# Linear-attention layers, gated linear attention and switch-routed expert rows

A Trainium2 kernel in raw Bass, and a series of changes to it. Each change is traced through the code, then its result is given.

The kernel embeds token ids, runs four layers of head-wise linear attention and feed-forward, then a gated linear attention stage and a router that picks one of 16 experts per token. A loop of PAIRS trips handles two streams, each a tile of four 128-token sequences with four PSUM banks of its own, and stream 1 runs four stages behind stream 0. Pool gathers embedding rows and scatters routed rows into slots_dram by indirect DMA; a second loop of eight trips reads each expert's 1280 slots back, normalises, transposes and multiplies them, and scatters the results into out. The five engines run separate instruction streams, and order comes from semaphores raised by completing instructions and awaited at counts that grow with the trip number.

## The inputs

The reference program's inputs, by name, type and shape:

~~~text
x: int32 [128, 128]
L0_tok_emb: float32 [8000, 128]
L0_tok_pos_enc: float32 [1026, 128]
L0_tok_Wq: float32 [4, 128, 128]
L0_tok_bq: float32 [4, 128]
L0_tok_Wk: float32 [4, 128, 128]
L0_tok_bk: float32 [4, 128]
L0_tok_Wv: float32 [4, 128, 128]
L0_tok_bv: float32 [4, 128]
L0_tok_Wo: float32 [4, 128, 128]
L0_tok_bo: float32 [4, 128]
L0_tok_ln1_g: float32 [4, 128]
L0_tok_ln1_b: float32 [4, 128]
L0_tok_W1: float32 [4, 128, 512]
L0_tok_b1: float32 [4, 512]
L0_tok_W2: float32 [4, 512, 128]
L0_tok_b2: float32 [4, 128]
L0_tok_ln2_g: float32 [4, 128]
L0_tok_ln2_b: float32 [4, 128]
L0_attn_Wq: float32 [128, 64]
L0_attn_Wk: float32 [128, 64]
L0_attn_Wv: float32 [128, 128]
L0_attn_Wg: float32 [128, 128]
L0_attn_Wgk1: float32 [128, 16]
L0_attn_Wgk2: float32 [16, 64]
L0_attn_bgk2: float32 [64]
L0_attn_Wo: float32 [128, 128]
L0_ffn_switch_w: float32 [16, 128]
L0_ffn_switch_b: float32 [16]
L0_ffn_expert_w: float32 [16, 128, 128]
L0_ffn_expert_b: float32 [16, 128]
~~~

## The kernel

This version passes the check below. Parts that the changes do not touch are left out, as marked.

~~~python
from contextlib import ExitStack
import concourse.bass as bass
from concourse import mybir
F32 = mybir.dt.float32
BF16 = mybir.dt.bfloat16
I32 = mybir.dt.int32
U32 = mybir.dt.uint32
ALU = mybir.AluOpType
ACT = mybir.ActivationFunctionType
AX_X = mybir.AxisListType.X
P = 128
D = 128
LAYERS = 4
HEAD = 16
DFF = 512
FB = DFF // P
S = 128
SEQS = 4
TILE = SEQS * S
STREAMS = 2
GH = 4
GK = 16
GV = 32
HALF = S // 2
E = 16
ROW = D + 4
CHUNKS = 10
SLOTS = CHUNKS * P
FAR = 1.0e6
LAG = 4
VEC = ["bq", "bk", "bv", "bo", "ln1_g", "ln1_b", "b2", "ln2_g", "ln2_b", "b1_0", "b1_1", "b1_2", "b1_3"]
NV = len(VEC)
STAGES = ["embed"]
# ... lines 34 to 36 left out
def stage_order():
    for i in range(len(STAGES) + LAG):
        if i < len(STAGES):
            yield 0, STAGES[i]
        if i >= LAG:
            yield 1, STAGES[i - LAG]
def build(nc, tok, emb, pos, wq, wk, wv, wo, w1, w2, vec, gq, gk, gv, gg, gk1_t, gk2, gb, go, go_t, sw, sb, ew, eb, out):
    VOCAB = emb.shape[0]
    B = tok.shape[1] - STREAMS * SEQS
    N = B * S
    TILES = B // SEQS
    PAIRS = TILES // STREAMS
    CAP = int(1.2 * N / E)
    assert CAP <= SLOTS and E * SLOTS < FAR and N < FAR
    with ExitStack() as ctx:
        def sbuf(name, shape, dt=F32):
            return ctx.enter_context(nc.sbuf_tensor(name, shape, dt))
        def sem(name):
            return ctx.enter_context(nc.semaphore(name))
        slots_dram = nc.dram_tensor("slot_rows", (E * SLOTS, ROW), F32, kind="Internal").ap()
# ... lines 57 to 108 left out
        def per_stream(name, shape, dt=F32):
            return [sbuf(f"{name}{s}", shape, dt) for s in range(STREAMS)]
# ... lines 111 to 152 left out
        banks = [[ctx.enter_context(nc.psum_tensor(f"bank{s}{i}", [P, 512], F32)) for i in range(4)]
# ... lines 154 to 163 left out
        def each(name):
            return [sem(f"{name}{s}") for s in range(STREAMS)]
# ... lines 166 to 204 left out
        f_xT = sem("f_xT")
        f_y = sem("f_y")
        f_o = sem("f_o")
        f_id = sem("f_id")
        f_out = [sem("f_out0"), sem("f_out1")]
        pool_step = sem("pool_step")
        rank_i = sbuf("rank_i", [P, SEQS, E], I32)
        token_i = sbuf("token_i", [P, SEQS], I32)
        prep_v = sem("prep_v")
        row_free = each("row_free")
        plain_free = each("plain_free")
        f_free = [sem("f_free0"), sem("f_free1")]
        r_before = sem("r_before")
        r_slot = each("r_slot")
        void_col = sbuf("void_col", [P, 1])
        tile_start = [sbuf(f"tile_start{s}", [P, 1]) for s in range(STREAMS)]
        R_BEF = STREAMS * SEQS + 1
        ftr = banks[0]
        fyb = banks[1]
        xfT = [t[0], u[0], cx[0], sq[0]]
        zero_col = sbuf("zero_col", [P, 1])
# ... lines 226 to 229 left out
        NG_ACT = 13
        NG_DVE = 11
        NG_POOL = 2
        R_ACT = 8
        R_DVE = 19
        WLOADS = 24
        block = ctx.enter_context(nc.Block())
        PER_Y = 2 * LAYERS + 1
        def slot_rows(e):
            return slots_dram[bass.ds(e * SLOTS, SLOTS), :].rearrange("(p c) r -> p c r", p=P)
        alone = {e: sem(f"alone_{e}") for e in ("pool", "dve")}
        def wait_alone(eng, s, value):
            eng.wait_ge(s, value)
            eng.sem_inc(alone["pool" if eng.engine == nc.gpsimd.engine else "dve"], 1)
        @block.sync
        def _(sp):
            loads = [
                (vecs[:], vec), (posT[:], pos), (wqs[:], wq.rearrange("l i o -> i l o")),
                (wks[:], wk.rearrange("l i o -> i l o")), (wvs[:], wv.rearrange("l i o -> i l o")),
                (wos[:], wo.rearrange("l i o -> i l o")), (w1s[:], w1.rearrange("l i o -> i l o")),
                (w2s[:], w2.rearrange("l (j i) o -> i l j o", i=P)),
                (gvs[:], gv), (ggs[:], gg), (gk1s[:], gk1_t), (gos[:], go), (sws[:], sw), (ews[:], ew),
                (ebs[:], eb), (sbs[:], sb.partition_broadcast(P)), (goT[:], go_t),
            ]
            with nc.allow_non_contiguous_dma("small operands, once"):
                pads = [(gqs, gq), (gks, gk), (gk2s, gk2)]
                sp.wait_ge(const2, 1)
                for dst, src in loads:
                    sp.dma_start(dst, src).then_inc(load_w, 16)
                for dst, src in pads:
                    sp.dma_start(dst[:].rearrange("p (h c) -> p h c", h=GH)[:, :, 0:GK],
                                 src.rearrange("p (h c) -> p h c", h=GH)).then_inc(load_w, 16)
                for h in range(GH):
                    sp.dma_start(gbs[32 * h:32 * h + GK, :], gb[h * GK:(h + 1) * GK, :]).then_inc(load_w, 16)
                for c in range(E * CHUNKS // 10):
                    sp.dma_start(slots_dram[c * SLOTS:(c + 1) * SLOTS, :].rearrange("(p c) r -> p c r", p=P),
                                 void_row[:].unsqueeze(1).to_broadcast([P, CHUNKS, ROW])).then_inc(void_out, 16)
            for s in range(STREAMS):
                with nc.allow_non_contiguous_dma("token ids of a tile"):
                    sp.dma_start(ids[s][:], tok[:, s * SEQS:(s + 1) * SEQS]).then_inc(ids_in[s], 16)
            def store_plain(it, s):
                sp.wait_ge(r_act[s], it * R_ACT + R_ACT)
                sp.dma_start(out_tile(it, s), plain[s][:]).then_inc(plain_out[s], 16)
            def out_tile(it, s):
                return out[bass.ds(it * (STREAMS * TILE) + s * TILE, TILE), :].rearrange("(q p) d -> p q d", p=P)
            with sp.Fori(0, PAIRS) as it:
                for s in range(STREAMS):
                    sp.wait_ge(idx_done[s], it + 1)
                    with nc.allow_non_contiguous_dma("token ids of a tile"):
                        sp.dma_start(ids[s][:], tok[:, bass.ds(it * (STREAMS * SEQS) + (STREAMS + s) * SEQS, SEQS)]) \
                            .then_inc(ids_in[s], 16)
                for s in range(STREAMS):
                    store_plain(it, s)
                for s in range(STREAMS):
                    sp.wait_ge(row_out[s], it * (16 * SEQS) + 16 * SEQS)
                    sp.sem_inc(row_free[s], 1)
                    sp.wait_ge(plain_out[s], it * 16 + 16)
                    sp.sem_inc(plain_free[s], 1)
            for s in range(STREAMS):
                sp.wait_ge(plain_out[s], 16 * PAIRS)
                sp.wait_ge(ids_in[s], 16 * (PAIRS + 1))
            for s in range(STREAMS):
                sp.wait_ge(row_out[s], 16 * SEQS * PAIRS)
            for b in range(2):
                sp.dma_start(xin[b][:], slot_rows(b)).then_inc(f_in[b], 16)
            with sp.Fori(0, E // 2 - 1) as e2:
                for b in range(2):
                    sp.wait_ge(f_o, e2 * (2 * CHUNKS) + (b + 1) * CHUNKS + 4)
                    sp.wait_ge(f_id, e2 * 2 + b + 1)
                    sp.dma_start(xin[b][:], slot_rows(e2 * 2 + b + 2)).then_inc(f_in[b], 16)
                for b in range(2):
                    sp.wait_ge(f_out[b], e2 * (16 * CHUNKS) + 16 * CHUNKS)
                    sp.sem_inc(f_free[b], 1)
            for b in range(2):
                sp.wait_ge(f_out[b], 16 * CHUNKS * E // 2)
        @block.tensor
        def _(pe):
            pe.wait_ge(load_w, 16 * WLOADS)
            pe.wait_ge(const, 5)
            pe.wait_ge(prep_dve, 1)
            b0, b1_, b2_, b3 = banks[0]
            for l in range(LAYERS):
                v = vecs[:, l * NV:(l + 1) * NV]
                if l > 0:
# ... lines 314 to 332 left out
            def embed(it, s):
                b = banks[s][0]
                pe.wait_ge(rows_in[s], it * (16 * SEQS) + 16 * SEQS)
                for q in range(SEQS):
                    mm = pe.transpose(b[:, q * S:(q + 1) * S], rows[s][:, q, :], ident[:])
                mm.then_inc(embT[s], 1)
            def qkv(it, s, l):
                if l == 0:
                    pe.wait_ge(x0[s], it + 1)
                else:
                    pe.wait_ge(s_y[s], it * PER_Y + 2 * l)
                for i, w in enumerate((wqs, wks, wvs)):
                    pe.matmul(banks[s][i][:], w[:, l, :], x[s][:], start=True, stop=True).then_inc(s_qkv[s], 1)
            def sums(it, s, l):
                pe.wait_ge(s_elu[s], it * (2 * LAYERS) + 2 * l + 2)
                pe.matmul(banks[s][3][:], head_sum[:], kf[s][:], start=True, stop=True).then_inc(s_sum[s], 1)
                pe.wait_ge(s_kv[s], it * LAYERS + l + 1)
                pe.matmul(banks[s][1][:], head_sum[:], kv[s][:], start=True, stop=True).then_inc(s_sum[s], 1)
            def mix(it, s, l):
                pe.matmul(banks[s][0][:], res1[:, l, :], x[s][:], start=True, stop=False)
                pe.wait_ge(s_cx[s], it * LAYERS + l + 1)
                pe.matmul(banks[s][0][:], wos[:, l, :], cx[s][:], start=False, stop=True).then_inc(s_z[s], 1)
            def var(it, s, n, b):
                pe.wait_ge(s_sq[s], it * PER_Y + n + 1)
                pe.matmul(banks[s][b][:], mean_all[:], sq[s][:], start=True, stop=True).then_inc(s_var[s], 1)
            def up(it, s, l):
                pe.wait_ge(s_y[s], it * PER_Y + 2 * l + 1)
                for j, b in enumerate((3, 1, 2, 0)):
                    pe.matmul(banks[s][b][:], w1s[:, l, j * P:(j + 1) * P], n1[s][:], start=True, stop=True) \
                        .then_inc(s_h[s], 1)
            def down(it, s, l):
                for j in range(FB):
                    pe.wait_ge(s_relu[s], it * (FB * LAYERS) + FB * l + j + 1)
                    if j == 0:
                        pe.matmul(banks[s][3][:], res2[:, l, :], n1[s][:], start=True, stop=False)
                    mm = pe.matmul(banks[s][3][:], w2s[:, l, j, :], hid[s][:, j, :], start=False, stop=j == FB - 1)
                mm.then_inc(s_z[s], 1)
            def centre_(it, s):
                pe.wait_ge(s_y[s], it * PER_Y + 2 * LAYERS)
                pe.matmul(banks[s][0][:], res3[:], x[s][:], start=True, stop=True).then_inc(s_z[s], 1)
            def gates(it, s):
                pe.wait_ge(s_y[s], it * PER_Y + PER_Y)
                for b, w in enumerate((gates_w, gqs, gks, ggs)):
                    pe.matmul(banks[s][b][:], w[:], hid[s][:, 0, :], start=True, stop=True).then_inc(g_proj[s], 1)
            def values(it, s):
                pe.wait_ge(g_act[s], it * NG_ACT + 1)
                pe.wait_ge(g_dve[s], it * NG_DVE + 1)
                for q in range(SEQS):
                    mm = pe.matmul(banks[s][0][:, q * S:(q + 1) * S], hid[s][:, 0, q * S:(q + 1) * S], gvs[:],
                                   start=True, stop=True)
                mm.then_inc(g_proj[s], 1)
# ... lines 384 to 395 left out
            def outs(it, s):
                for h in range(GH):
                    pe.wait_ge(g_mask[s], it * GH + h + 1)
                    for q in range(SEQS):
                        mm = pe.matmul(banks[s][0][32 * h:32 * h + 32, q * S:(q + 1) * S],
                                       V[s][:, q * S + 32 * h:q * S + 32 * h + 32],
                                       hid[s][:, h, q * S:(q + 1) * S], start=True, stop=True)
                mm.then_inc(g_o[s], 1)
            def ovar(it, s):
                pe.wait_ge(g_act[s], it * NG_ACT + 11)
                pe.matmul(banks[s][1][:], mean_v[:], sq[s][:], start=True, stop=True).then_inc(g_o[s], 1)
            def project(it, s):
                pe.wait_ge(g_hT[s], it + 1)
                pe.wait_ge(g_pool[s], it * NG_POOL + 2)
                for q in range(SEQS):
                    c = slice(q * S, (q + 1) * S)
                    pe.matmul(banks[s][2][:, c], cx[s][:, c], gos[:], start=True, stop=False)
                    pe.matmul(banks[s][2][:, c], hT[s][:, c], ident[:], start=False, stop=True)
                for q in range(SEQS):
                    c = slice(q * S, (q + 1) * S)
                    pe.matmul(banks[s][3][:, q * E:(q + 1) * E], cx[s][:, c], gocsw[:], start=True, stop=False)
                    mm = pe.matmul(banks[s][3][:, q * E:(q + 1) * E], hT[s][:, c], csw[:], start=False, stop=True)
                mm.then_inc(g_h2[s], 1)
            def route(it, s):
                pe.wait_ge(r_dve[s], it * R_DVE + 11)
                o = ohb[s][:].rearrange("p q e -> p (q e)")
                pe.matmul(banks[s][1][:, 0:SEQS * E], tri[:], o, start=True, stop=True)
                pe.matmul(banks[s][1][:, SEQS * E:2 * SEQS * E], ones_b[:], o, start=True, stop=True) \
                    .then_inc(r_cnt[s], 1)
# ... lines 425 to 460 left out
            def expert_chunk(e, c, cc):
                pe.wait_ge(f_xf, e * CHUNKS + c + 1)
                pe.transpose(ftr[cc % 4][:, 0:P], xfn[cc % 4][:, 0:P], ident[:]).then_inc(f_tr, 1)
            def expert_product(e, c, cc):
                pe.wait_ge(f_xT, e * CHUNKS + c + 1)
                pe.wait_ge(f_o, e * CHUNKS + c + 1)
                o = fyb[cc % 4][:, 0:P]
                pe.matmul(o, xfT[cc % 4][:, 0:P], ews[:, bass.ds(e, 1), :].rearrange("p a d -> p (a d)"),
                          start=True, stop=False)
                pe.matmul(o, ones_r[:], ebs[0:1, bass.ds(e, 1), :].rearrange("p a d -> p (a d)"),
                          start=False, stop=True).then_inc(f_y, 1)
            with pe.Fori(0, E // 2) as e2:
                for i in range(2 * CHUNKS + 1):
                    if i < 2 * CHUNKS:
                        expert_chunk(e2 * 2 + i // CHUNKS, i % CHUNKS, i)
                    if i >= 1:
                        expert_product(e2 * 2 + (i - 1) // CHUNKS, (i - 1) % CHUNKS, i - 1)
        @block.scalar
        def _(act):
            act.wait_ge(ready, 1)
            def qkv(it, s, l):
                act.wait_ge(s_qkv[s], it * (3 * LAYERS) + 3 * l + 1)
                act.activation(eq[s][:], banks[s][0][:], ACT.Exp, bias=zcol[:, 0, l:l + 1]).then_inc(s_exp[s], 1)
                act.wait_ge(s_qkv[s], it * (3 * LAYERS) + 3 * l + 2)
                act.activation(ek[s][:], banks[s][1][:], ACT.Exp, bias=zcol[:, 2, l:l + 1]).then_inc(s_exp[s], 1)
            def sums(it, s, l):
                act.wait_ge(s_tu[s], it * (2 * LAYERS) + 2 * l + 1)
                act.activation(t[s][:], t[s][:], ACT.Ln, bias=eps_attn[:]).then_inc(s_rcp[s], 1)
                act.wait_ge(s_rcp[s], it * (2 * LAYERS) + 2 * l + 1)
                act.activation(t[s][:], t[s][:], ACT.Exp, scale=-1.0).then_inc(s_rcp[s], 1)
            def square(it, s, n, b, shift):
                act.wait_ge(s_z[s], it * PER_Y + n + 1)
                act.activation(sq[s][:], banks[s][b][:], ACT.Square, bias=shift).then_inc(s_sq[s], 1)
            def deviation(it, s, n, b, eps):
                act.wait_ge(s_var[s], it * PER_Y + n + 1)
                act.activation(rs[s][:], banks[s][b][:], ACT.Ln, bias=eps[:]).then_inc(s_rs[s], 1)
                act.wait_ge(s_rs[s], it * (2 * PER_Y) + 2 * n + 1)
                act.activation(rs[s][:], rs[s][:], ACT.Exp, scale=-0.5).then_inc(s_rs[s], 1)
            def gates(it, s):
                act.wait_ge(g_proj[s], it * 5 + 1)
                act.activation(lsp[s][:], banks[s][0][:], ACT.Abs, bias=gbs[:]).then_inc(g_act[s], 1)
                act.wait_ge(g_act[s], it * NG_ACT + 1)
                act.activation(lsp[s][:], lsp[s][:], ACT.Exp, scale=-1.0).then_inc(g_act[s], 1)
                act.wait_ge(g_act[s], it * NG_ACT + 2)
                act.activation(lsp[s][:], lsp[s][:], ACT.Ln, bias=one_c[:]).then_inc(g_act[s], 1)
                act.wait_ge(g_dve[s], it * NG_DVE + 2)
                act.activation(hid[s][:, 1, :], hid[s][:, 2, :], ACT.Exp, scale=-1.0).then_inc(g_act[s], 1)
                act.wait_ge(g_act[s], it * NG_ACT + 4)
# ... lines 509 to 511 left out
            def values(it, s):
                act.wait_ge(g_proj[s], it * 5 + 5)
                act.wait_ge(g_dve[s], it * NG_DVE + 3)
                act.activation(V[s][:], banks[s][0][:], ACT.Copy).then_inc(g_act[s], 1)
            def decay(it, s):
                act.wait_ge(g_dve[s], it * NG_DVE + 5)
                act.activation(eQ[s][:], dG[s][:], ACT.Exp, scale=1.0 / 16).then_inc(g_act[s], 1)
                act.activation(eK[s][:], dG[s][:], ACT.Exp, scale=-1.0 / 16).then_inc(g_act[s], 1)
                act.wait_ge(g_dve[s], it * NG_DVE + 6)
                act.activation(eX[s][:, 0:SEQS * HALF], dX[s][:, 0:SEQS * HALF], ACT.Exp, scale=1.0 / 16) \
                    .then_inc(g_act[s], 1)
            def outs(it, s):
                act.wait_ge(g_o[s], it * 2 + 1)
                act.activation(sq[s][:], banks[s][0][:], ACT.Square).then_inc(g_act[s], 1)
            def ovar(it, s):
                act.wait_ge(g_o[s], it * 2 + 2)
                act.activation(rs[s][:], banks[s][1][:], ACT.Ln, bias=eps_norm[:]).then_inc(g_act[s], 1)
                act.wait_ge(g_act[s], it * NG_ACT + 12)
                act.activation(rs[s][:], rs[s][:], ACT.Exp, scale=-0.5).then_inc(g_act[s], 1)
            def project(it, s):
                act.wait_ge(g_h2[s], it + 1)
                act.wait_ge(row_free[s], it + 1)
                act.activation(row[s][:, :, 0:D], banks[s][2][:].rearrange("p (q d) -> p q d", q=SEQS), ACT.Copy) \
                    .then_inc(r_act[s], 1)
            def stats(it, s):
                act.wait_ge(r_dve[s], it * R_DVE + 2)
                act.activation(lnv[s][:], mv[s][:, :, 1], ACT.Ln, bias=eps_norm[:]).then_inc(r_act[s], 1)
                act.wait_ge(r_act[s], it * R_ACT + 2)
                act.activation(row[s][:, :, D + 1], lnv[s][:], ACT.Exp, scale=-0.5).then_inc(r_act[s], 1)
            def route(it, s):
                act.wait_ge(r_dve[s], it * R_DVE + 6)
                act.activation(ex[s][:], lgm[s][:], ACT.Exp).then_inc(r_act[s], 1)
            def slots(it, s):
                act.wait_ge(r_dve[s], it * R_DVE + 17)
                act.wait_ge(plain_free[s], it + 1)
                for q in range(SEQS):
                    act.activation(plain[s][:, q, :], row[s][:, q, 0:D], ACT.Identity, bias=sc3[s][:, q:q + 1],
                                   scale=sc2[s][:, q:q + 1]).then_inc(r_act[s], 1)
            with act.Fori(0, PAIRS) as it:
                for s, name in stage_order():
                    if name == "centre":
                        square(it, s, 2 * LAYERS, 0, zcen[:])
                    elif name == "cvar":
                        deviation(it, s, 2 * LAYERS, 2, eps_norm)
# ... lines 556 to 585 left out
            with act.Fori(0, E // 2) as e2:
                for i in range(2 * CHUNKS):
                    act.wait_ge(f_tr, e2 * (2 * CHUNKS) + i + 1)
                    act.activation(xfT[i % 4][:, 0:P], ftr[i % 4][:, 0:P], ACT.Copy).then_inc(f_xT, 1)
        @block.vector
        def _(dve):
# ... lines 592 to 594 left out
            def col(l, name):
                i = l * NV + VEC.index(name)
                return vecs[:, i:i + 1]
            for l in range(LAYERS):
                beta = col(l - 1, "ln2_b") if l else zero_col[:]
                dve.tensor_tensor(work[:, l, 0:1], col(l, "bo"), beta, ALU.add)
                last = dve.tensor_tensor(work[:, l, 1:2], col(l, "b2"), col(l, "ln1_b"), ALU.add)
            last.then_inc(prep_dve, 1)
            k = 0
            wm = []
# ... lines 605 to 655 left out
            def token_rows(it, s):
                n = it * 3
                dve.wait_ge(ids_in[s], it * 16 + 16)
                dve.tensor_scalar(idf[s][:], ids[s][:], 0.0, float(VOCAB), ALU.is_lt, ALU.mult).then_inc(idx_step[s], 1)
                dve.tensor_copy(idn[s][:], ids[s][:]).then_inc(idx_step[s], 1)
                dve.wait_ge(idx_step[s], n + 2)
                dve.tensor_tensor(idf[s][:], idf[s][:], idn[s][:], ALU.add).then_inc(idx_step[s], 1)
                dve.wait_ge(idx_step[s], n + 3)
                dve.tensor_scalar(idx[s][:], idf[s][:], 0.0, float(VOCAB - 1), ALU.max, ALU.min) \
                    .then_inc(idx_done[s], 1)
# ... lines 666 to 668 left out
            def embed(it, s):
                dve.wait_ge(embT[s], it + 1)
                dve.scalar_tensor_tensor(out=x[s][:].rearrange("p (q t) -> p q t", q=SEQS),
                                         in0=banks[s][0][:].rearrange("p (q t) -> p q t", q=SEQS), scalar=D ** 0.5,
                                         in1=posT[:].unsqueeze(1).to_broadcast([P, SEQS, S]),
                                         op0=ALU.mult, op1=ALU.add).then_inc(x0[s], 1)
            def qkv(it, s, l):
                for i, (e, f, b) in enumerate(((eq, qf, 0), (ek, kf, 1))):
                    dve.wait_ge(s_min[s], it * (2 * LAYERS) + 2 * l + i + 1)
                    dve.scalar_tensor_tensor(out=f[s][:], in0=banks[s][b][:], scalar=zcol[:, 2 * i + 1, l:l + 1],
                                             in1=e[s][:], op0=ALU.add, op1=ALU.max).then_inc(s_elu[s], 1)
                dve.wait_ge(s_qkv[s], it * (3 * LAYERS) + 3 * l + 3)
                dve.wait_ge(s_elu[s], it * (2 * LAYERS) + 2 * l + 2)
                dve.scalar_tensor_tensor(out=kv[s][:], in0=banks[s][2][:], scalar=zcol[:, 4, l:l + 1], in1=kf[s][:],
                                         op0=ALU.add, op1=ALU.mult).then_inc(s_kv[s], 1)
            def sums(it, s, l):
                dve.wait_ge(s_sum[s], it * (2 * LAYERS) + 2 * l + 1)
                dve.tensor_tensor(t[s][:], banks[s][3][:], qf[s][:], ALU.mult).then_inc(s_tu[s], 1)
                dve.wait_ge(s_sum[s], it * (2 * LAYERS) + 2 * l + 2)
                dve.tensor_tensor(u[s][:], banks[s][1][:], qf[s][:], ALU.mult).then_inc(s_tu[s], 1)
            def normed(it, s, n, b, shift, dst):
                dve.wait_ge(s_rs[s], it * (2 * PER_Y) + 2 * n + 2)
                dve.scalar_tensor_tensor(out=dst, in0=banks[s][b][:], scalar=shift, in1=rs[s][:],
                                         op0=ALU.add, op1=ALU.mult).then_inc(s_y[s], 1)
            def up(it, s, l):
                for j, b in enumerate((3, 1, 2, 0)):
                    dve.wait_ge(s_h[s], it * (FB * LAYERS) + FB * l + j + 1)
                    dve.tensor_scalar(hid[s][:, j, :], banks[s][b][:], zb1[:, l, j:j + 1], 0.0, ALU.add, ALU.max) \
                        .then_inc(s_relu[s], 1)
            def gates(it, s):
                dve.wait_ge(g_proj[s], it * 5 + 1)
                dve.wait_ge(g_act[s], it * NG_ACT + 1)
                dve.tensor_scalar(mn[s][:], banks[s][0][:], gbs[:], 0.0, ALU.add, ALU.min).then_inc(g_dve[s], 1)
                dve.wait_ge(g_proj[s], it * 5 + 4)
                dve.tensor_scalar(hid[s][:, 2, :], banks[s][3][:], -40.0, None, ALU.max).then_inc(g_dve[s], 1)
                dve.wait_ge(g_act[s], it * NG_ACT + 3)
                dve.wait_ge(g_dve[s], it * NG_DVE + 1)
                dve.tensor_tensor(lsp[s][:], mn[s][:], lsp[s][:], ALU.subtract).then_inc(g_dve[s], 1)
                dve.wait_ge(g_dve[s], it * NG_DVE + 3)
                dve.tensor_tensor_scan(G[s][:], restart[:].rearrange("p q t -> p (q t)"), lsp[s][:], 0.0,
                                       ALU.mult, ALU.add).then_inc(g_dve[s], 1)
            def decay(it, s):
                dve.wait_ge(g_dve[s], it * NG_DVE + 4)
                g4 = G[s][:].rearrange("p (q f t) -> p q f t", q=SEQS, f=2)
                mids = g4[:, :, :, HALF // 2 - 1:HALF // 2]
                dve.tensor_tensor(dG[s][:].rearrange("p (a t) -> p a t", t=HALF),
                                  G[s][:].rearrange("p (a t) -> p a t", t=HALF),
                                  G[s][:].rearrange("p (a t) -> p a t", t=HALF)[:, :, HALF // 2 - 1:HALF // 2]
                                  .to_broadcast([P, 2 * SEQS, HALF]), ALU.subtract).then_inc(g_dve[s], 1)
                dve.tensor_tensor(dX[s][:, 0:SEQS * HALF].rearrange("p (q t) -> p q t", q=SEQS),
                                  mids[:, :, 1, :].to_broadcast([P, SEQS, HALF]), g4[:, :, 0, :], ALU.subtract) \
                    .then_inc(g_dve[s], 1)
                dve.wait_ge(g_proj[s], it * 5 + 2)
                dve.wait_ge(g_act[s], it * NG_ACT + 8)
                dve.scalar_tensor_tensor(out=Q[s][:], in0=banks[s][1][:], scalar=GK ** -0.5, in1=eQ[s][:],
                                         op0=ALU.mult, op1=ALU.mult).then_inc(g_dve[s], 1)
                dve.wait_ge(g_proj[s], it * 5 + 3)
                dve.wait_ge(g_act[s], it * NG_ACT + 9)
                dve.tensor_tensor(K0[s][:], banks[s][2][:], eK[s][:], ALU.mult).then_inc(g_dve[s], 1)
                dve.wait_ge(g_act[s], it * NG_ACT + 10)
                k4 = banks[s][2][:].rearrange("p (q f t) -> p q f t", q=SEQS, f=2)
                dve.tensor_tensor(K1[s][:].rearrange("p (q f t) -> p q f t", q=SEQS, f=2)[:, :, 0, :], k4[:, :, 0, :],
                                  eX[s][:, 0:SEQS * HALF].rearrange("p (q t) -> p q t", q=SEQS), ALU.mult) \
                    .then_inc(g_dve[s], 1)
                dve.wait_ge(g_act[s], it * NG_ACT + 6)
                dve.wait_ge(g_hT[s], it + 1)
                dve.tensor_tensor(gsil[s][:], banks[s][3][:], hid[s][:, 1, :], ALU.mult).then_inc(g_dve[s], 1)
            def scores(it, s):
                dve.wait_ge(g_score[s], it * GH + 1)
# ... lines 738 to 743 left out
            def ovar(it, s):
                dve.wait_ge(g_act[s], it * NG_ACT + 13)
                dve.tensor_tensor(u[s][:], banks[s][0][:], rs[s][:], ALU.mult).then_inc(g_dve[s], 1)
            def project(it, s):
                n = it * R_DVE
                dve.wait_ge(r_act[s], it * R_ACT + 1)
                for q in range(SEQS):
                    last = dve.bn_stats(st[s][:, q, :], row[s][:, q, 0:D])
                last.then_inc(r_dve[s], 1)
                wait_alone(dve, r_dve[s], n + 1)
                for q in range(SEQS):
                    last = dve.bn_aggr(mv[s][:, q, :], st[s][:, q, :])
                last.then_inc(r_dve[s], 1)
            def bc(a, n=E):
                return a.unsqueeze(2).to_broadcast([P, SEQS, n])
            def stats(it, s):
                n = it * R_DVE
                dve.wait_ge(r_act[s], it * R_ACT + 3)
                raw = banks[s][3][:, 0:SEQS * E].rearrange("p (q e) -> p q e", q=SEQS)
                dve.tensor_tensor(lg[s][:], raw, bc(row[s][:, :, D + 1]), ALU.mult).then_inc(r_dve[s], 1)
                dve.wait_ge(r_dve[s], n + 3)
                dve.tensor_tensor(lg[s][:], lg[s][:], sbs[:].unsqueeze(1).to_broadcast([P, SEQS, E]), ALU.add) \
                    .then_inc(r_dve[s], 1)
                dve.wait_ge(r_dve[s], n + 4)
                dve.tensor_reduce(mx[s][:], lg[s][:], AX_X, ALU.max).then_inc(r_dve[s], 1)
                dve.wait_ge(r_dve[s], n + 5)
                dve.tensor_tensor(lgm[s][:], lg[s][:], bc(mx[s][:]), ALU.subtract).then_inc(r_dve[s], 1)
                dve.tensor_tensor(cand[s][:], lg[s][:], bc(mx[s][:]), ALU.is_equal).then_inc(r_dve[s], 1)
                dve.wait_ge(r_dve[s], n + 7)
                dve.tensor_tensor(cand[s][:], cand[s][:], rank[:], ALU.mult).then_inc(r_dve[s], 1)
                dve.wait_ge(r_dve[s], n + 8)
                dve.tensor_reduce(m2[s][:], cand[s][:], AX_X, ALU.max).then_inc(r_dve[s], 1)
                dve.wait_ge(r_dve[s], n + 9)
                dve.tensor_tensor(oh[s][:], rank[:], bc(m2[s][:]), ALU.is_equal).then_inc(r_dve[s], 1)
                dve.tensor_tensor(ohb[s][:], rank[:], bc(m2[s][:]), ALU.is_equal).then_inc(r_dve[s], 1)
# ... lines 779 to 803 left out
            def slots(it, s):
                m = it * 7
                cnt = banks[s][1][:, 0:SEQS * E].rearrange("p (q e) -> p q e", q=SEQS)
                dve.tensor_tensor(pick[s][:], cnt, before[:, s * SEQS:(s + 1) * SEQS, :], ALU.add) \
                    .then_inc(r_slot[s], 1)
                dve.wait_ge(r_slot[s], m + 1)
                dve.tensor_tensor(pick[s][:], pick[s][:], oh[s][:], ALU.mult).then_inc(r_slot[s], 1)
                if s == STREAMS - 1:
                    dve.tensor_copy(before[:, 0, :], before[:, STREAMS * SEQS, :]).then_inc(r_before, 1)
                    dve.wait_ge(r_before, it * R_BEF + R_BEF)
                dve.wait_ge(r_slot[s], m + 2)
                dve.tensor_reduce(place[s][:], pick[s][:], AX_X, ALU.add).then_inc(r_slot[s], 1)
                dve.tensor_scalar(slot_f[s][:], m2[s][:], -float(SLOTS), float(E * SLOTS - 1), ALU.mult, ALU.add) \
                    .then_inc(r_slot[s], 1)
                dve.wait_ge(r_slot[s], m + 4)
                dve.tensor_scalar(over[s][:], place[s][:], float(CAP), FAR, ALU.is_gt, ALU.mult).then_inc(r_slot[s], 1)
                dve.tensor_tensor(slot_f[s][:], slot_f[s][:], place[s][:], ALU.add).then_inc(r_slot[s], 1)
                dve.wait_ge(r_slot[s], m + 6)
                dve.tensor_tensor(slot[s][:], slot_f[s][:], over[s][:], ALU.add).then_inc(r_slot[s], 1)
            with dve.Fori(0, PAIRS) as it:
                for s, name in stage_order():
# ... lines 825 to 853 left out
                        up(it, s, name[1])
                    elif name[0] == "var2":
                        normed(it, s, 2 * name[1] + 1, 3, zdown[:, name[1]:name[1] + 1], x[s][:])
            def row_number(e, b):
                dve.tensor_copy(idp[b][:], xin[b][:, :, D + 3]).then_inc(f_id, 1)
            def norm_chunk(e2, i):
                b, c = i // CHUNKS, i % CHUNKS
                if c == 0:
                    dve.wait_ge(f_in[b], e2 * 16 + 16)
                    dve.wait_ge(f_free[b], e2 + 1)
                    row_number(e2, b)
                if i >= 4:
                    dve.wait_ge(f_tr, e2 * (2 * CHUNKS) + i - 3)
                dve.tensor_scalar(xfn[i % 4][:, 0:D], xin[b][:, c, 0:D], xin[b][:, c, D:D + 1],
                                  xin[b][:, c, D + 1:D + 2], ALU.subtract, ALU.mult).then_inc(f_xf, 1)
            def finish_chunk(e2, i):
                b, c = i // CHUNKS, i % CHUNKS
                dve.wait_ge(f_y, e2 * (2 * CHUNKS) + i + 1)
                dve.scalar_tensor_tensor(out=yo[b][:, c, :], in0=fyb[i % 4][:, 0:D], scalar=xin[b][:, c, D + 2:D + 3],
                                         in1=xin[b][:, c, 0:D], op0=ALU.mult, op1=ALU.add).then_inc(f_o, 1)
            with dve.Fori(0, E // 2) as e2:
                for i in range(2 * CHUNKS + 3):
                    if i < 2 * CHUNKS:
                        norm_chunk(e2, i)
                    if i >= 3:
                        finish_chunk(e2, i - 3)
        @block.gpsimd
        def _(pool):
            for a in (gqs, gks, gk2s, gbs):
                pool.memset(a[:], 0.0)
            pool.memset(void_row[:], FAR)
            pool.memset(onesf[:], 1.0).then_inc(const2, 1)
            for a, v in ((ident, 0.0), (mean_all, 1.0 / D), (ones_b, 1.0), (ones_r, 1.0),
                         (eps_attn, 1e-6), (eps_tower, 1e-3), (eps_norm, 1e-5), (one_c, 1.0), (restart, 1.0),
                         (tile_start[0], 0.0), (tile_start[1], float(TILE))):
                last = pool.memset(a[:], v)
            last.then_inc(pool_step, 1)
            pool.wait_ge(pool_step, 1)
            pool.memset(restart[:, :, 0:1], 0.0)
            pool.affine_select(out=ident[:], in_=ident[:], compare_op=ALU.not_equal, fill=1.0, base=0,
                               pattern=[[-1, P]], channel_multiplier=1).then_inc(pool_step, 1)
            pool.affine_select(out=causal[:], in_=onesf[:], compare_op=ALU.is_ge, fill=0.0, base=0,
                               pattern=[[1, P]], channel_multiplier=-1).then_inc(pool_step, 1)
            for m, w in ((head_sum, HEAD), (mean_v, GV)):
                pool.affine_select(out=m[:].rearrange("p (g c) -> p g c", c=w),
                                   in_=onesf[:].rearrange("p (g c) -> p g c", c=w), compare_op=ALU.is_ge, fill=0.0,
                                   base=0, pattern=[[-w, P // w], [0, w]], channel_multiplier=1).then_inc(pool_step, 1)
            pool.wait_ge(pool_step, 5)
            for m, w in ((head_sum, HEAD), (mean_v, GV)):
                pool.affine_select(out=m[:].rearrange("p (g c) -> p g c", c=w),
                                   in_=m[:].rearrange("p (g c) -> p g c", c=w), compare_op=ALU.is_ge, fill=0.0,
                                   base=w - 1, pattern=[[w, P // w], [0, w]], channel_multiplier=-1) \
                    .then_inc(pool_step, 1)
            pool.tensor_copy(tri[:], causal[:]).then_inc(const, 1)
            pool.iota(rank_i[:], [[0, SEQS], [-1, E]], base=E, channel_multiplier=0).then_inc(pool_step, 1)
            pool.iota(token_i[:], [[S, SEQS]], base=0, channel_multiplier=1).then_inc(pool_step, 1)
            pool.wait_ge(pool_step, 9)
            pool.tensor_scalar(mean_v[:], mean_v[:], 1.0 / GV, None, ALU.mult).then_inc(const, 1)
            pool.tensor_copy(rank[:], rank_i[:])
            pool.tensor_copy(token_no[:], token_i[:]).then_inc(const, 1)
            pool.tensor_tensor(centre[:], ident[:], mean_all[:], ALU.subtract).then_inc(const, 1)
            def gather(it, s):
                wait_alone(pool, idx_done[s], it + 1)
                for q in range(SEQS):
                    pool.indirect_dma_start(rows[s][:, q, :], None, emb, bass.IndirectOffsetOnAxis(
                        ap=idx[s][:, q:q + 1], axis=0), bounds_check=VOCAB - 1, oob_is_err=False) \
                        .then_inc(rows_in[s], 16)
            for s in range(STREAMS):
                gather(0, s)
                pool.sem_inc(row_free[s], 1)
                pool.sem_inc(plain_free[s], 1)
            for b in range(2):
                pool.sem_inc(f_free[b], 1)
            pool.sem_inc(f_o, 4)
            pool.wait_ge(void_out, 16 * E)
            pool.wait_ge(ready, 1)
            def qkv(it, s, l):
                for i, e in enumerate((eq, ek)):
                    wait_alone(pool, s_exp[s], it * (2 * LAYERS) + 2 * l + i + 1)
                    pool.tensor_scalar(e[s][:], e[s][:], 1.0, None, ALU.min).then_inc(s_min[s], 1)
            def sums(it, s, l):
                pool.wait_ge(s_rcp[s], it * (2 * LAYERS) + 2 * l + 2)
                pool.wait_ge(s_tu[s], it * (2 * LAYERS) + 2 * l + 2)
                pool.tensor_tensor(cx[s][:], u[s][:], t[s][:], ALU.mult).then_inc(s_cx[s], 1)
            def centre_(it, s):
                i = (LAYERS - 1) * NV
                g, b = i + VEC.index("ln2_g"), i + VEC.index("ln2_b")
                wait_alone(pool, s_y[s], it * PER_Y + 2 * LAYERS)
                pool.tensor_scalar(hT[s][:], x[s][:], vecs[:, g:g + 1], vecs[:, b:b + 1], ALU.mult, ALU.add) \
                    .then_inc(g_hT[s], 1)
            def decay(it, s):
                wait_alone(pool, g_dve[s], it * NG_DVE + 8)
                k = [a[s][:].rearrange("p (q f t) -> p q f t", q=SEQS, f=2)[:, :, 1, :] for a in (K1, K0)]
                pool.tensor_copy(k[0], k[1]).then_inc(g_pool[s], 1)
            def ovar(it, s):
                pool.wait_ge(g_dve[s], it * NG_DVE + 11)
                pool.tensor_tensor(cx[s][:], u[s][:], gsil[s][:], ALU.mult).then_inc(g_pool[s], 1)
            def scatter(it, s):
                pool.wait_ge(r_slot[s], it * 7 + 7)
                wait_alone(pool, r_dve[s], it * R_DVE + 19)
                for q in range(SEQS):
                    pool.indirect_dma_start(slots_dram, bass.IndirectOffsetOnAxis(ap=slot[s][:, q:q + 1], axis=0),
                                            row[s][:, q, :], None, bounds_check=E * SLOTS - 1, oob_is_err=False) \
                        .then_inc(row_out[s], 16)
            with pool.Fori(0, PAIRS) as it:
                for s, name in stage_order():
# ... lines 960 to 967 left out
                        ovar(it, s)
                    elif name == "slots":
                        scatter(it, s)
                    elif name[0] == "qkv":
                        qkv(it, s, name[1])
                    elif name[0] == "sums":
                        sums(it, s, name[1])
            for s in range(STREAMS):
                pool.wait_ge(rows_in[s], 16 * SEQS * (PAIRS + 1))
                pool.wait_ge(plain_out[s], 16 * PAIRS)
            with pool.Fori(0, E // 2) as e2:
                for b in range(2):
                    for c in range(CHUNKS):
                        wait_alone(pool, f_o, e2 * (2 * CHUNKS) + b * CHUNKS + c + 5)
                        pool.indirect_dma_start(out, bass.IndirectOffsetOnAxis(ap=idp[b][:, c:c + 1], axis=0),
                                                yo[b][:, c, :], None, bounds_check=N - 1, oob_is_err=False) \
                            .then_inc(f_out[b], 16)
_VECS = {"bq": "L0_tok_bq", "bk": "L0_tok_bk", "bv": "L0_tok_bv", "bo": "L0_tok_bo", "ln1_g": "L0_tok_ln1_g",
         "ln1_b": "L0_tok_ln1_b", "b2": "L0_tok_b2", "ln2_g": "L0_tok_ln2_g", "ln2_b": "L0_tok_ln2_b"}
def kernel(**inputs):
# ... lines 988 to 1015 left out
    for name, v in ins:
        v = np.ascontiguousarray(v)
        arrays[f"in_{name}"] = v
        args.append(nc.dram_tensor(f"in_{name}", v.shape, mybir.dt.from_np(v.dtype), kind="ExternalInput").ap())
    b = a["x"].shape[0]
    args.append(nc.dram_tensor("out_rows", (b * S, D), F32, kind="ExternalOutput").ap())
# ... lines 1022 to 1025 left out
~~~

## The check

Each version is built for the chip and then run in the instruction-level simulator with its race detector on. The run must end, and the outputs must be finite and agree with the reference within bounds. A version can fail by a data race (a PSUM bank conflict among them), a semaphore race, a deadlock, NaN or inf, wrong values, a read of memory that it has not written, or a refusal by the build. The simulator fills memory that was never written with NaN and refuses most reads of bytes that still belong to an earlier tile.

## Change 1, to the kernel above

~~~diff
--- before.py
+++ after.py
@@ -477,6 +477,7 @@
                         expert_product(e2 * 2 + (i - 1) // CHUNKS, (i - 1) % CHUNKS, i - 1)
         @block.scalar
         def _(act):
+            act.preload_act_table_set("natural_log_exp_and_others")
             act.wait_ge(ready, 1)
             def qkv(it, s, l):
                 act.wait_ge(s_qkv[s], it * (3 * LAYERS) + 3 * l + 1)
@@ -683,9 +684,11 @@
                                          op0=ALU.add, op1=ALU.mult).then_inc(s_kv[s], 1)
             def sums(it, s, l):
                 dve.wait_ge(s_sum[s], it * (2 * LAYERS) + 2 * l + 1)
-                dve.tensor_tensor(t[s][:], banks[s][3][:], qf[s][:], ALU.mult).then_inc(s_tu[s], 1)
+                dve.scalar_tensor_tensor(out=t[s][:], in0=qf[s][:], scalar=1.0, in1=banks[s][3][:],
+                                         op0=ALU.add, op1=ALU.mult).then_inc(s_tu[s], 1)
                 dve.wait_ge(s_sum[s], it * (2 * LAYERS) + 2 * l + 2)
-                dve.tensor_tensor(u[s][:], banks[s][1][:], qf[s][:], ALU.mult).then_inc(s_tu[s], 1)
+                dve.scalar_tensor_tensor(out=u[s][:], in0=qf[s][:], scalar=1.0, in1=banks[s][1][:],
+                                         op0=ALU.add, op1=ALU.mult).then_inc(s_tu[s], 1)
             def normed(it, s, n, b, shift, dst):
                 dve.wait_ge(s_rs[s], it * (2 * PER_Y) + 2 * n + 2)
                 dve.scalar_tensor_tensor(out=dst, in0=banks[s][b][:], scalar=shift, in1=rs[s][:],
@@ -930,7 +933,10 @@
             def qkv(it, s, l):
                 for i, e in enumerate((eq, ek)):
                     wait_alone(pool, s_exp[s], it * (2 * LAYERS) + 2 * l + i + 1)
-                    pool.tensor_scalar(e[s][:], e[s][:], 1.0, None, ALU.min).then_inc(s_min[s], 1)
+                    if i == 0:
+                        pool.tensor_scalar(e[s][:], e[s][:], 1.0, -1.0, ALU.min, ALU.add).then_inc(s_min[s], 1)
+                    else:
+                        pool.tensor_scalar(e[s][:], e[s][:], 1.0, None, ALU.min).then_inc(s_min[s], 1)
             def sums(it, s, l):
                 pool.wait_ge(s_rcp[s], it * (2 * LAYERS) + 2 * l + 2)
                 pool.wait_ge(s_tu[s], it * (2 * LAYERS) + 2 * l + 2)
~~~

The change preloads an activation table set, subtracts 1.0 from the clamped eq on the Pool engine, and adds 1.0 to qf where sums forms t and u. Two things are to be checked: whether qf[s] + 1.0, built with zcol[:, 1, l:l + 1], stays positive and cancels between t and u in cx, and whether every scalar-engine function finds its table after preload_act_table_set.

Write z for bank 0 plus column 0, w for bank 0 plus column 1, and m for min(exp(z), 1). Pool now leaves m − 1 in eq[s], so the vector engine stores qf[s] = max(w, m − 1). Both lines in sums add 1.0, so the factor is max(w + 1, m) where it was max(w, m). Since m − 1 is never below −1, and bank 3 sums kf[s], which is at least the clamped exponential in ek[s], t[s] is never negative and Ln sees at least 1e-6. The same factor multiplies banks 3 and 1 and divides out in cx[s]. Where m exceeds w + 1, both forms are m, so small factors stay small beside 1e-6. For the branches of max(w, m) to meet at z = 0, w is z + 1; w + 1 then wins only above z ≈ −1.84, where the old factor already exceeded 0.15.

The printed functions are Exp, Ln, Square, Abs, Copy and Identity. The Trainium skill (ScalarE: Activation LUTs) puts exp and ln in this set and says that a compiler pass loads a set before every activation needing one. Each function finds its table.

Verdict: it passes the check.

Result: the version passed the check.

## Change 2, to the kernel above

~~~diff
--- before.py
+++ after.py
@@ -879,7 +879,7 @@
                         finish_chunk(e2, i - 3)
         @block.gpsimd
         def _(pool):
-            for a in (gqs, gks, gk2s, gbs):
+            for a in (gqs, gks, gk2s):
                 pool.memset(a[:], 0.0)
             pool.memset(void_row[:], FAR)
             pool.memset(onesf[:], 1.0).then_inc(const2, 1)
~~~

The change takes gbs out of the list of buffers that the Pool engine clears to 0.0 before the weight loads. Two things are to be checked: whether every partition of gbs that gates reads as a bias or scalar is written, including those outside the four GK-row loads, and whether the padding partitions of lsp, G, Q and K0 stay finite.

The sync engine writes gbs with four loads, `gbs[32 * h:32 * h + GK, :]` with GK = 16. They cover partitions 0–15, 32–47, 64–79 and 96–111, which is 64 of 128. The memset was the write for the other 64. In gates the scalar engine runs `act.activation(lsp[s][:], banks[s][0][:], ACT.Abs, bias=gbs[:])`; the bank is [P, 512], so all 128 partitions take a bias. Partitions 16–31, 48–63, 80–95 and 112–127 are read without any write. The vector engine's `dve.tensor_scalar(mn[s][:], banks[s][0][:], gbs[:], ...)` waits for g_act + 1, which that Abs raises, so of these two reads the Abs meets the unwritten bytes first.

The padding does not stay finite by construction either. That bias flows through lsp into G, then dG, then eQ and eK. In Q the padded columns of gqs, still cleared to 0.0, give a zero bank value, but it is multiplied by eQ, and zero times infinity or NaN is NaN. K0 meets the same with eK. Stale SBUF bytes could do this on a chip; under the check the read itself is refused.

Verdict: it reads memory that it has not written, or goes out of bounds.

Result: the version read memory that it had not written, or went out of bounds.

~~~text
RuntimeError: Attempt to read data for sbuf tensor gbs (id: 48) accessed memory that's partially uninitialized
~~~

## Change 3, to the kernel above

~~~diff
--- before.py
+++ after.py
@@ -211,9 +211,6 @@
         rank_i = sbuf("rank_i", [P, SEQS, E], I32)
         token_i = sbuf("token_i", [P, SEQS], I32)
         prep_v = sem("prep_v")
-        row_free = each("row_free")
-        plain_free = each("plain_free")
-        f_free = [sem("f_free0"), sem("f_free1")]
         r_before = sem("r_before")
         r_slot = each("r_slot")
         void_col = sbuf("void_col", [P, 1])
@@ -280,16 +277,11 @@
                             .then_inc(ids_in[s], 16)
                 for s in range(STREAMS):
                     store_plain(it, s)
-                for s in range(STREAMS):
-                    sp.wait_ge(row_out[s], it * (16 * SEQS) + 16 * SEQS)
-                    sp.sem_inc(row_free[s], 1)
-                    sp.wait_ge(plain_out[s], it * 16 + 16)
-                    sp.sem_inc(plain_free[s], 1)
             for s in range(STREAMS):
-                sp.wait_ge(plain_out[s], 16 * PAIRS)
+                sp.wait_ge(plain_out[s], 16 * PAIRS + 16)
                 sp.wait_ge(ids_in[s], 16 * (PAIRS + 1))
             for s in range(STREAMS):
-                sp.wait_ge(row_out[s], 16 * SEQS * PAIRS)
+                sp.wait_ge(row_out[s], 16 * SEQS * PAIRS + 16)
             for b in range(2):
                 sp.dma_start(xin[b][:], slot_rows(b)).then_inc(f_in[b], 16)
             with sp.Fori(0, E // 2 - 1) as e2:
@@ -297,11 +289,8 @@
                     sp.wait_ge(f_o, e2 * (2 * CHUNKS) + (b + 1) * CHUNKS + 4)
                     sp.wait_ge(f_id, e2 * 2 + b + 1)
                     sp.dma_start(xin[b][:], slot_rows(e2 * 2 + b + 2)).then_inc(f_in[b], 16)
-                for b in range(2):
-                    sp.wait_ge(f_out[b], e2 * (16 * CHUNKS) + 16 * CHUNKS)
-                    sp.sem_inc(f_free[b], 1)
             for b in range(2):
-                sp.wait_ge(f_out[b], 16 * CHUNKS * E // 2)
+                sp.wait_ge(f_out[b], 16 * CHUNKS * E // 2 + 16)
         @block.tensor
         def _(pe):
             pe.wait_ge(load_w, 16 * WLOADS)
@@ -530,7 +519,7 @@
                 act.activation(rs[s][:], rs[s][:], ACT.Exp, scale=-0.5).then_inc(g_act[s], 1)
             def project(it, s):
                 act.wait_ge(g_h2[s], it + 1)
-                act.wait_ge(row_free[s], it + 1)
+                act.wait_ge(row_out[s], it * (16 * SEQS) + 16)
                 act.activation(row[s][:, :, 0:D], banks[s][2][:].rearrange("p (q d) -> p q d", q=SEQS), ACT.Copy) \
                     .then_inc(r_act[s], 1)
             def stats(it, s):
@@ -543,7 +532,7 @@
                 act.activation(ex[s][:], lgm[s][:], ACT.Exp).then_inc(r_act[s], 1)
             def slots(it, s):
                 act.wait_ge(r_dve[s], it * R_DVE + 17)
-                act.wait_ge(plain_free[s], it + 1)
+                act.wait_ge(plain_out[s], it * 16 + 16)
                 for q in range(SEQS):
                     act.activation(plain[s][:, q, :], row[s][:, q, 0:D], ACT.Identity, bias=sc3[s][:, q:q + 1],
                                    scale=sc2[s][:, q:q + 1]).then_inc(r_act[s], 1)
@@ -860,7 +849,7 @@
                 b, c = i // CHUNKS, i % CHUNKS
                 if c == 0:
                     dve.wait_ge(f_in[b], e2 * 16 + 16)
-                    dve.wait_ge(f_free[b], e2 + 1)
+                    dve.wait_ge(f_out[b], e2 * (16 * CHUNKS) + 16)
                     row_number(e2, b)
                 if i >= 4:
                     dve.wait_ge(f_tr, e2 * (2 * CHUNKS) + i - 3)
@@ -879,17 +868,16 @@
                         finish_chunk(e2, i - 3)
         @block.gpsimd
         def _(pool):
-            for a in (gqs, gks, gk2s, gbs):
+            for a in (gqs, gks, gk2s):
                 pool.memset(a[:], 0.0)
             pool.memset(void_row[:], FAR)
             pool.memset(onesf[:], 1.0).then_inc(const2, 1)
             for a, v in ((ident, 0.0), (mean_all, 1.0 / D), (ones_b, 1.0), (ones_r, 1.0),
                          (eps_attn, 1e-6), (eps_tower, 1e-3), (eps_norm, 1e-5), (one_c, 1.0), (restart, 1.0),
                          (tile_start[0], 0.0), (tile_start[1], float(TILE))):
-                last = pool.memset(a[:], v)
-            last.then_inc(pool_step, 1)
+                pool.memset(a[:], v)
+            pool.memset(restart[:, :, 0:1], 0.0).then_inc(pool_step, 1)
             pool.wait_ge(pool_step, 1)
-            pool.memset(restart[:, :, 0:1], 0.0)
             pool.affine_select(out=ident[:], in_=ident[:], compare_op=ALU.not_equal, fill=1.0, base=0,
                                pattern=[[-1, P]], channel_multiplier=1).then_inc(pool_step, 1)
             pool.affine_select(out=causal[:], in_=onesf[:], compare_op=ALU.is_ge, fill=0.0, base=0,
@@ -920,10 +908,10 @@
                         .then_inc(rows_in[s], 16)
             for s in range(STREAMS):
                 gather(0, s)
-                pool.sem_inc(row_free[s], 1)
-                pool.sem_inc(plain_free[s], 1)
+                pool.sem_inc(row_out[s], 16)
+                pool.sem_inc(plain_out[s], 16)
             for b in range(2):
-                pool.sem_inc(f_free[b], 1)
+                pool.sem_inc(f_out[b], 16)
             pool.sem_inc(f_o, 4)
             pool.wait_ge(void_out, 16 * E)
             pool.wait_ge(ready, 1)
@@ -974,7 +962,7 @@
                         sums(it, s, name[1])
             for s in range(STREAMS):
                 pool.wait_ge(rows_in[s], 16 * SEQS * (PAIRS + 1))
-                pool.wait_ge(plain_out[s], 16 * PAIRS)
+                pool.wait_ge(plain_out[s], 16 * PAIRS + 16)
             with pool.Fori(0, E // 2) as e2:
                 for b in range(2):
                     for c in range(CHUNKS):
~~~

The change replaces the row_free, plain_free and f_free relays with direct waits on row_out, plain_out and f_out, drops the gbs memset, and moves restart's second memset before the pool_step wait. Two things are to be checked: whether every gbs partition read in gates is written, and whether semaphores raised by both pool.sem_inc and DMAs prove all earlier transfers complete at the new thresholds.

The loads of `gbs[32 * h:32 * h + GK, :]` write 64 of 128 partitions, while gates passes all of `gbs[:]` as a bias. Without the memset that is a second fault. It is met later, because the tensor engine waits for `const` to reach 5, and Pool raises const only after its opening memsets. For the semaphores, row_out[s] starts at 16 and gains 64 per trip, and project waits for `it * (16 * SEQS) + 16`, the whole total so far. plain_out gains 16 per trip and f_out 160 per pass, with matching thresholds. As counts these hold.

The opening memsets break first. The loop writes all of restart with 1.0 and continues to tile_start without a semaphore. Then `pool.memset(restart[:, :, 0:1], 0.0)` overwrites part of the same bytes, and the wait on pool_step now stands behind it. No semaphore orders the two writes, which is a data race on restart. By the Trainium skill (GPSIMD Engine Reference) each Q7 core finishes its share before starting the next instruction, and both writes split by the same partitions, so the hazard that the page describes, bytes that a different core wrote, does not arise here; the race detector still requires a semaphore.

Verdict: it fails with a data race.

Result: the version failed with a data race.

~~~text
RaceCondition: Single-core race (core 0)
WRITE(restart) without proper synchronization with prior op WRITE(restart) which is Pool instruction #18, but this WRITE is only synchronized with Pool instructions through #4.
Prior Instruction I-2335 :  PL Memset out=[dt.float32@restart_set:[[512, 128], [1, 512]]] mode=Const constant=1065353216 
Current Instruction I-2338 :  PL Memset out=[dt.float32@restart_set:[[512, 128], [128, 4]]] mode=Const constant=0  update:S[pool_step]++1
~~~

## Change 4, on top of change 1

~~~diff
--- before.py
+++ after.py
@@ -477,7 +477,6 @@
                         expert_product(e2 * 2 + (i - 1) // CHUNKS, (i - 1) % CHUNKS, i - 1)
         @block.scalar
         def _(act):
-            act.preload_act_table_set("natural_log_exp_and_others")
             act.wait_ge(ready, 1)
             def qkv(it, s, l):
                 act.wait_ge(s_qkv[s], it * (3 * LAYERS) + 3 * l + 1)
@@ -676,7 +675,7 @@
             def qkv(it, s, l):
                 for i, (e, f, b) in enumerate(((eq, qf, 0), (ek, kf, 1))):
                     dve.wait_ge(s_min[s], it * (2 * LAYERS) + 2 * l + i + 1)
-                    dve.scalar_tensor_tensor(out=f[s][:], in0=banks[s][b][:], scalar=zcol[:, 2 * i + 1, l:l + 1],
+                    dve.scalar_tensor_tensor(out=f[s][:], in0=banks[s][b][:], scalar=zcol[:, 3 * i, l:l + 1],
                                              in1=e[s][:], op0=ALU.add, op1=ALU.max).then_inc(s_elu[s], 1)
                 dve.wait_ge(s_qkv[s], it * (3 * LAYERS) + 3 * l + 3)
                 dve.wait_ge(s_elu[s], it * (2 * LAYERS) + 2 * l + 2)
~~~

The change removes the activation table preload and makes the vector engine's qkv take its added column from zcol[:, 3 * i, l:l + 1] instead of zcol[:, 2 * i + 1, l:l + 1]. Two things are to be checked: whether column 0 matches the eq already lowered by 1.0 while ek keeps column 3, and whether every activation gets its table without preload_act_table_set.

The scalar engine computes eq[s] with `bias=zcol[:, 0, l:l + 1]`, so z is bank 0 plus column 0. For i = 0 the index 3 * i is 0, and the linear branch is now that same z. Pool left min(exp(z), 1) − 1, so qf[s] is z for z ≥ 0 and exp(z) − 1 for z < 0, which is never below z. Adding 1.0 in sums gives z + 1 or exp(z), the ELU-plus-one feature. The value in eq[s] is at least −1 even when rounded, and bank 3 sums kf[s], which is not negative, so t[s] is not negative and Ln receives at least 1e-6; one shared factor enters t[s] and u[s]. For i = 1, 3 * i and 2 * i + 1 are both 3, and ek is only clamped, so kf[s] is unchanged. Column 0 matches.

The removed preload line raised no semaphore; the block now opens with `act.wait_ge(ready, 1)`. The printed functions are Exp, Ln, Square, Abs, Copy and Identity. The Trainium skill (ScalarE: Activation LUTs) says that a compiler pass puts a load before every activation needing one, so each function still gets its table.

Verdict: it passes the check.

Result: the version passed the check.
